# Embedding lookups, pairwise bilinear field interactions, and a three-layer MLP

A Trainium2 kernel in raw Bass, and a series of changes to it. Each change is traced through the code, then its result is given.

The batch of 2048 is taken in four chunks of 512. For each of 32 fields the gpsimd queue gathers embedding rows into a ring of four `rows` slots, the scalar engine duplicates them, and the tensor engine transposes them into `xt_ps`; scalar and vector engines then split each field into `x_high` and `x_low`. The 128 entries of `UNITS` are contracted with `kw` into `t_ps`, multiplied by the partner fields into `prod`, and summed over the embedding axis with `sel` matmuls into `z_ps`, from which `copy_z` and the sync queue carry them to `z_dram`. `EVENTS` and `SUMS_AT` fix one issue order of units, field preparations and sums for the scalar, vector and tensor engines, and counting semaphores with thresholds per chunk order the engines against each other. After the last chunk the three dense layers run with most of their operands laid over `kw`.

## The inputs

The reference program's inputs, by name, type and shape:

~~~text
dense_ctx: float32 [2048, 16]
ids: int32 [2048, 32]
tbl_0: float32 [1000, 64]
tbl_1: float32 [1000, 64]
tbl_2: float32 [1250, 64]
tbl_3: float32 [12500, 64]
tbl_4: float32 [1250, 64]
tbl_5: float32 [125000, 64]
tbl_6: float32 [125000, 64]
tbl_7: float32 [12500, 64]
tbl_8: float32 [12500, 64]
tbl_9: float32 [1250, 64]
tbl_10: float32 [1000, 64]
tbl_11: float32 [1250, 64]
tbl_12: float32 [1250, 64]
tbl_13: float32 [1250, 64]
tbl_14: float32 [12500, 64]
tbl_15: float32 [125000, 64]
tbl_16: float32 [1250, 64]
tbl_17: float32 [1250, 64]
tbl_18: float32 [1250, 64]
tbl_19: float32 [1000, 64]
tbl_20: float32 [1000, 64]
tbl_21: float32 [12500, 64]
tbl_22: float32 [12500, 64]
tbl_23: float32 [1000, 64]
tbl_24: float32 [12500, 64]
tbl_25: float32 [1000, 64]
tbl_26: float32 [1250, 64]
tbl_27: float32 [1250, 64]
tbl_28: float32 [1250, 64]
tbl_29: float32 [1250, 64]
tbl_30: float32 [1250, 64]
tbl_31: float32 [1250, 64]
W_top1: float32 [512, 512]
b_top1: float32 [512]
W_top2: float32 [512, 256]
b_top2: float32 [256]
W_top3: float32 [256, 1]
L0_rec_kernel: float32 [64, 496, 64]
~~~

## The kernel

This version passes the check below.

~~~python
from contextlib import ExitStack
import concourse.bass as bass
from concourse import mybir
F32 = mybir.dt.float32
F32R = mybir.dt.float32r
I32 = mybir.dt.int32
ALU = mybir.AluOpType
ACT = mybir.ActivationFunctionType
P = 128
BATCH, FIELDS, E = 2048, 32, 64
PAIRS = FIELDS * (FIELDS - 1) // 2
DENSE, H1, H2 = 16, 512, 256
CHUNK = 512
CHUNKS = BATCH // CHUNK
SUBS = CHUNK // P
GROUPS = FIELDS // 2
ROW_SLOTS = 4
SPLIT_SLOTS = 4
PROD_SLOTS = 3
STAGE_SLOTS = 3
STAGE_UNITS = 2
AHEAD = 4
DOUBLED_AHEAD = 2
KT = H1 // P
OT = H1 // P
HT = H2 // P
SEL_ROWS = 32
LAST_ROWS = SEL_ROWS - DENSE // 4
def plan_units():
    units = []
    for g in range(1, GROUPS):
        if g % 2:
            units.append(("diag", g // 2))
        units += [("full", a, g) for a in range(g)]
    return units
UNITS = plan_units()
NU = len(UNITS)
STAGES = NU // STAGE_UNITS
UNIT_AT = {u: n for n, u in enumerate(UNITS)}
def sum_plan():
    return [(n, x) for n, u in enumerate(UNITS) for x in range(1 if u[0] == "diag" else 2)]
SUMS = sum_plan()
PER_TILE = 4 * SEL_ROWS // 2
def pairs_of(n, x):
    u = UNITS[n]
    if u[0] == "diag":
        return [(4 * u[1], 4 * u[1] + 1), (4 * u[1] + 2, 4 * u[1] + 3)]
    return [(2 * u[1], 2 * u[2] + x), (2 * u[1] + 1, 2 * u[2] + x)]
def last_unit_of(f):
    if f == 0:
        return None
    return UNIT_AT[("diag", f // 4)] if f % 4 == 1 else UNIT_AT[("full", f // 2 - 1, f // 2)]
def plan_events():
    events = []
    for g in range(1, GROUPS):
        mine = [("unit", n) for n, u in enumerate(UNITS) if (u[0] == "diag" and 2 * u[1] + 1 == g) or
                (u[0] == "full" and u[2] == g)]
        mine.insert(1 if g < GROUPS - 1 else 3, ("prep", 2 * g + 2))
        mine.insert(3 if g < GROUPS - 1 else 6, ("prep", 2 * g + 3))
        events += mine
    return events + [("prep", FIELDS + f) for f in range(2, AHEAD)]
EVENTS = plan_events()
def plan_sums_at():
    at, issued = [], 0
    for kind, n in EVENTS:
        ready = sum(s[0] <= n - 2 for s in SUMS) if kind == "unit" else 0
        todo = []
        while ready - issued >= 4:
            todo += range(issued, issued + 4)
            issued += 4
        if kind == "unit" and issued < sum(s[0] <= n - PROD_SLOTS for s in SUMS):
            todo += range(issued, ready)
            issued = ready
        at.append(todo)
    return at, list(range(issued, len(SUMS)))
SUMS_AT, SUMS_LEFT = plan_sums_at()
def stage_target(n):
    return min(STAGES, 6 + 2 * n)
FIRST_STAGES = 6
STAGE_COLS = STAGE_UNITS * 2 * P
GROUP_OF = [2 * u[1] + 1 if u[0] == "diag" else u[2] for u in UNITS]
Z_LOADS = 5
MLP_LOADS = 2 + 4 + (CHUNKS - 1) * Z_LOADS
def tower_kernel(nc, ids, dense_t, k_units, w1, b1, w2, b2, w3, tables, y_out):
    ctx = ExitStack()
    with ctx:
        def sb(name, shape, dt=F32):
            return ctx.enter_context(nc.sbuf_tensor(name, shape, dt))
        def ps(name, shape):
            return ctx.enter_context(nc.psum_tensor(name, shape, F32))
        def sem(name):
            return ctx.enter_context(nc.semaphore(name))
        kw_at = -(-nc.sbuf_base // 32) * 32
        kw = sb("kw", [P, NU * 2 * P], F32R)
        x_pair = sb("x_pair", [P, GROUPS - 1, CHUNK])
        x_diag = sb("x_diag", [P, CHUNK])
        x_high = sb("x_high", [P, SPLIT_SLOTS, CHUNK], F32R)
        x_low = sb("x_low", [P, SPLIT_SLOTS, CHUNK], F32R)
        prod = sb("prod", [P, PROD_SLOTS, 2, CHUNK])
        rows = sb("rows", [P, ROW_SLOTS, SUBS, 2, E])
        z_out = sb("z_out", [P, CHUNK])
        k_raw = sb("k_raw", [P, STAGE_SLOTS, STAGE_UNITS * 2 * P])
        idx = sb("idx", [P, 2, FIELDS // 2 * SUBS], I32)
        ident = sb("ident", [P, P])
        sel = sb("sel", [P, 2 * SEL_ROWS])
        b1_sb = sb("b1_sb", [P, OT])
        b2_sb = sb("b2_sb", [P, HT])
        w3_sb = sb("w3_sb", [P, HT])
        taken = [kw_at]
        def over_kw(name, shape):
            t = nc.alloc_sbuf_tensor_at(name, shape, F32, offset=taken[0])
            n = 4
            for d in shape[1:]:
                n *= d
            taken[0] += n
            return t
        z_in = over_kw("z_in", [P, CHUNKS, KT, CHUNK])
        w1_sb = over_kw("w1_sb", [P, KT, H1])
        w2_sb = over_kw("w2_sb", [P, OT, H2])
        units_under_loads = -(-(taken[0] - kw_at) // (2 * P * 4))
        h1_sb = over_kw("h1_sb", [P, OT, CHUNK])
        h2_sb = over_kw("h2_sb", [P, HT, CHUNK])
        y_sb = over_kw("y_sb", [1, BATCH])
        assert taken[0] - kw_at <= NU * 2 * P * 4
        z_dram = nc.dram_tensor("z_scratch", [CHUNKS, KT, P, CHUNK], F32, kind="Internal").ap()
        t_ps = [ps(f"t_ps{i}", [P, 2, CHUNK]) for i in range(2)]
        z_ps = [ps(f"z_ps{i}", [P, CHUNK]) for i in range(2)]
        xt_ps = [ps(f"xt_ps{i}", [P, CHUNK]) for i in range(2)]
        idx_landed = [sem(f"idx_landed{i}") for i in range(2)]
        rows_landed = [sem(f"rows_landed{i}") for i in range(ROW_SLOTS)]
        k_landed = [sem(f"k_landed{i}") for i in range(STAGE_SLOTS)]
        small_landed = sem("small_landed")
        zeros_set = sem("zeros_set")
        ident_set = sem("ident_set")
        sel_zeros_set = sem("sel_zeros_set")
        sel_set = sem("sel_set")
        field_turn = sem("field_turn")
        rows_doubled = sem("rows_doubled")
        xt_ready = sem("xt_ready")
        x_copied = sem("x_copied")
        x_ready = sem("x_ready")
        k_high = sem("k_high")
        k_ready = sem("k_ready")
        t_ready = sem("t_ready")
        prod_ready = sem("prod_ready")
        prod_used = sem("prod_used")
        z_copied = sem("z_copied")
        z_stored = sem("z_stored")
        mlp_landed = sem("mlp_landed")
        z_last_landed = sem("z_last_landed")
        h1_summed = sem("h1_summed")
        h1_ready = sem("h1_ready")
        h2_summed = sem("h2_summed")
        h2_ready = sem("h2_ready")
        y_summed = sem("y_summed")
        y_ready = sem("y_ready")
        y_stored = sem("y_stored")
        block = ctx.enter_context(nc.Block())
        @block.sync
        def _(sp):
            def load_idx(c, half):
                sp.dma_start(idx[:, half, :], ids[c, half]).then_inc(idx_landed[half], 16)
            for half in range(2):
                load_idx(0, half)
            for s in range(STAGES):
                slot = s % STAGE_SLOTS
                if s >= STAGE_SLOTS:
                    sp.wait_ge(k_ready, s - STAGE_SLOTS + 1)
                src = k_units[:, s * STAGE_UNITS * 2 * P:(s + 1) * STAGE_UNITS * 2 * P]
                for half in range(2):
                    sp.dma_start(k_raw[64 * half:64 * half + 64, slot, :], src).then_inc(k_landed[slot], 16)
                if s == 4:
                    sp.dma_start(b1_sb[:, :], b1).then_inc(small_landed, 16)
                    sp.dma_start(b2_sb[:, :], b2).then_inc(small_landed, 16)
                    sp.dma_start(w3_sb[:, :], w3).then_inc(small_landed, 16)
            def store_z(c, k):
                sp.wait_ge(z_copied, c * KT + k + 1)
                sp.dma_start(z_dram[c, k], z_out[:, :]).then_inc(z_stored, 16)
            def next_idx(c, half):
                sp.wait_ge(rows_doubled, c * FIELDS + (half + 1) * (FIELDS // 2))
                load_idx(c + 1, half)
            def load_z(c, landed):
                sp.dma_start(z_in[:, c, 0:KT - 1, :], z_dram[c, 0:KT - 1].rearrange("k p b -> p k b")
                             ).then_inc(landed, 16)
                for q in range(4):
                    own = slice(SEL_ROWS * q, SEL_ROWS * q + LAST_ROWS)
                    sp.dma_start(z_in[own, c, KT - 1, :], z_dram[c, KT - 1, own, :]).then_inc(landed, 16)
            with sp.Fori(0, CHUNKS - 1) as c:
                store_z(c, 0)
                next_idx(c, 0)
                store_z(c, 1)
                store_z(c, 2)
                next_idx(c, 1)
                store_z(c, 3)
            store_z(CHUNKS - 1, 0)
            next_idx(CHUNKS - 1, 0)
            store_z(CHUNKS - 1, 1)
            sp.wait_ge(t_ready, (CHUNKS - 1) * NU + units_under_loads)
            sp.wait_ge(z_stored, (CHUNKS - 1) * KT * 16)
            sp.dma_start(w1_sb[:, :, :], w1).then_inc(mlp_landed, 16)
            sp.dma_start(w2_sb[:, :, :], w2).then_inc(mlp_landed, 16)
            for q in range(4):
                sp.dma_start(z_in[SEL_ROWS * q + LAST_ROWS:SEL_ROWS * (q + 1), :, KT - 1, :],
                             dense_t[q * (DENSE // 4):(q + 1) * (DENSE // 4), :].rearrange("d (c b) -> d c b", c=CHUNKS)
                             ).then_inc(mlp_landed, 16)
            for c in range(CHUNKS - 1):
                load_z(c, mlp_landed)
            store_z(CHUNKS - 1, 2)
            store_z(CHUNKS - 1, 3)
            sp.wait_ge(z_stored, CHUNKS * KT * 16)
            load_z(CHUNKS - 1, z_last_landed)
            sp.wait_ge(y_ready, CHUNKS)
            sp.dma_start(y_out, y_sb[:, :]).then_inc(y_stored, 16)
            sp.wait_ge(y_stored, 16)
        @block.gpsimd
        def _(pool):
            nc.gpsimd.memset(ident[:, :], 0.0).then_inc(zeros_set, 1)
            pool.wait_ge(zeros_set, 1)
            nc.gpsimd.affine_select(out=ident[:, :], in_=ident[:, :], compare_op=ALU.not_equal, fill=1.0,
                                    base=0, pattern=[[-1, P]], channel_multiplier=1).then_inc(ident_set, 1)
            def gather(c, f, first):
                half, at = f // (FIELDS // 2), f % (FIELDS // 2)
                if at == 0:
                    pool.wait_ge(idx_landed[half], c * 16 + 16)
                if not first or f >= ROW_SLOTS:
                    pool.wait_ge(xt_ready, c * FIELDS + f - ROW_SLOTS + 1)
                pool.sem_inc(field_turn, 1)
                for t in range(SUBS):
                    nc.gpsimd.indirect_dma_start(
                        out=rows[:, f % ROW_SLOTS, t, 0, :], out_offset=None, in_=tables[f],
                        in_offset=bass.IndirectOffsetOnAxis(ap=idx[:, half, at * SUBS + t:at * SUBS + t + 1], axis=0),
                    ).then_inc(rows_landed[f % ROW_SLOTS], 16)
            for f in range(FIELDS):
                gather(0, f, True)
            with pool.Fori(1, CHUNKS) as c:
                for f in range(FIELDS):
                    gather(c, f, False)
            for f in range(AHEAD + DOUBLED_AHEAD):
                gather(CHUNKS, f, False)
        @block.scalar
        def _(act):
            def double_rows(c, f):
                gathers = (c * (FIELDS // ROW_SLOTS) + f // ROW_SLOTS + 1) * SUBS
                act.wait_ge(rows_landed[f % ROW_SLOTS], gathers * 16)
                nc.scalar.activation(rows[:, f % ROW_SLOTS, :, 1, :], rows[:, f % ROW_SLOTS, :, 0, :],
                                     ACT.Copy).then_inc(rows_doubled, 1)
            def split_high(s):
                act.wait_ge(k_landed[s % STAGE_SLOTS], 32 * (s // STAGE_SLOTS + 1))
                nc.scalar.activation(kw[:, s * STAGE_COLS:(s + 1) * STAGE_COLS], k_raw[:, s % STAGE_SLOTS, :],
                                     ACT.Copy).then_inc(k_high, 1)
            def copy_field(c, f):
                act.wait_ge(xt_ready, c * FIELDS + f + 1)
                xt, g = xt_ps[f % 2], f % FIELDS // 2
                if f >= SPLIT_SLOTS and f != SPLIT_SLOTS:
                    act.wait_ge(t_ready, c * NU + last_unit_of(f - SPLIT_SLOTS) + 1)
                if f % 2 == 0:
                    side = slice(64, 128) if f % 4 else slice(0, 64)
                    if f >= 4:
                        act.wait_ge(prod_ready, c * NU + UNIT_AT[("diag", f // 4 - 1)] + 1)
                    nc.scalar.activation(x_diag[side, :], xt[side, :], ACT.Copy)
                if g < GROUPS - 1:
                    side = slice(64, 128) if f % 2 else slice(0, 64)
                    if f >= FIELDS:
                        act.wait_ge(prod_ready, c * NU + UNIT_AT[("full", g, GROUPS - 1)] + 1)
                    nc.scalar.activation(x_pair[side, g, :], xt[side, :], ACT.Copy)
                nc.scalar.activation(x_high[:, f % SPLIT_SLOTS, :], xt[:, :], ACT.Copy).then_inc(x_copied, 1)
            def copy_z(c, k, first):
                last_sum = min((k + 1) * PER_TILE, len(SUMS)) - 1
                act.wait_ge(prod_used, c * NU + SUMS[last_sum][0] + 1)
                if not first or k >= 1:
                    act.wait_ge(z_stored, (c * KT + k) * 16)
                nc.scalar.activation(z_out[:, :], z_ps[k % 2][:, :], ACT.Copy).then_inc(z_copied, 1)
            def chunk(c, first):
                staged, issued, copied = FIRST_STAGES, 0, 0
                for todo, (kind, n) in zip(SUMS_AT, EVENTS):
                    if kind == "unit":
                        while first and staged < stage_target(n):
                            split_high(staged)
                            staged += 1
                    else:
                        copy_field(c, n)
                        double_rows(c, n + DOUBLED_AHEAD)
                    if copied < (issued - 1) // PER_TILE:
                        copy_z(c, copied, first)
                        copied += 1
                    issued += len(todo)
                for k in range(copied, KT):
                    copy_z(c, k, first)
            for f in range(DOUBLED_AHEAD):
                double_rows(0, f)
            for s in range(FIRST_STAGES):
                split_high(s)
            for f in range(AHEAD):
                copy_field(0, f)
                double_rows(0, f + DOUBLED_AHEAD)
            chunk(0, True)
            with act.Fori(1, CHUNKS) as c:
                chunk(c, False)
            def relu_1(n, first):
                for o in range(OT):
                    act.wait_ge(h1_summed, n * OT + o + 1)
                    if not first and o == 0:
                        act.wait_ge(h2_summed, n * HT)
                    nc.scalar.activation(h1_sb[:, o, :], t_ps[o // 2][:, o % 2, :], ACT.Relu,
                                         bias=b1_sb[:, o:o + 1]).then_inc(h1_ready, 1)
            def relu_2(n, first):
                for o in range(HT):
                    act.wait_ge(h2_summed, n * HT + o + 1)
                    if not first and o == 0:
                        act.wait_ge(y_summed, n)
                    nc.scalar.activation(h2_sb[:, o, :], z_ps[o][:, :], ACT.Relu,
                                         bias=b2_sb[:, o:o + 1]).then_inc(h2_ready, 1)
            act.wait_ge(small_landed, 48)
            relu_1(0, True)
            relu_2(0, True)
            with act.Fori(1, CHUNKS - 1) as n:
                relu_1(n, False)
                relu_2(n, False)
            relu_1(CHUNKS - 1, False)
            relu_2(CHUNKS - 1, False)
        @block.vector
        def _(dve):
            def split_low(s):
                cols = slice(s * STAGE_COLS, (s + 1) * STAGE_COLS)
                dve.wait_ge(k_high, s + 1)
                nc.vector.tensor_tensor(kw[64:128, cols], k_raw[64:128, s % STAGE_SLOTS, :],
                                        kw[64:128, cols].bitcast(F32), ALU.subtract).then_inc(k_ready, 1)
            def low_part(c, f):
                dve.wait_ge(x_copied, c * FIELDS + f + 1)
                slot = f % SPLIT_SLOTS
                nc.vector.tensor_tensor(x_low[:, slot, :], xt_ps[f % 2][:, :], x_high[:, slot, :].bitcast(F32),
                                        ALU.subtract).then_inc(x_ready, 1)
            def multiply(c, n, first):
                dve.wait_ge(t_ready, c * NU + n + 1)
                if n >= PROD_SLOTS:
                    dve.wait_ge(prod_used, c * NU + n - PROD_SLOTS + 1)
                elif not first:
                    dve.wait_ge(prod_used, c * NU)
                if UNITS[n][0] == "diag":
                    nc.vector.tensor_tensor(prod[:, n % PROD_SLOTS, 0, :], t_ps[n % 2][:, 0, :], x_diag[:, :],
                                            ALU.mult).then_inc(prod_ready, 1)
                else:
                    x_i = x_pair[:, UNITS[n][1]:UNITS[n][1] + 1, :].to_broadcast([P, 2, CHUNK])
                    nc.vector.tensor_tensor(prod[:, n % PROD_SLOTS, :, :], t_ps[n % 2][:, :, :], x_i,
                                            ALU.mult).then_inc(prod_ready, 1)
            def chunk(c, first):
                staged = FIRST_STAGES
                for kind, n in EVENTS:
                    if kind == "unit":
                        while first and staged < stage_target(n):
                            split_low(staged)
                            staged += 1
                        multiply(c, n, first)
                    else:
                        low_part(c, n)
            nc.vector.memset(sel[:, :], 0.0).then_inc(sel_zeros_set, 1)
            dve.wait_ge(sel_zeros_set, 1)
            nc.vector.memset(sel[0:64, SEL_ROWS - 2:SEL_ROWS - 1], 1.0).then_inc(sel_set, 1)
            nc.vector.memset(sel[64:128, SEL_ROWS - 1:SEL_ROWS], 1.0).then_inc(sel_set, 1)
            for s in range(FIRST_STAGES):
                split_low(s)
            for f in range(AHEAD):
                low_part(0, f)
            chunk(0, True)
            with dve.Fori(1, CHUNKS) as c:
                chunk(c, False)
            with dve.Fori(0, CHUNKS) as n:
                dve.wait_ge(y_summed, n + 1)
                nc.vector.tensor_copy(y_sb[0:1, bass.ds(n * CHUNK, CHUNK)], xt_ps[0][0:1, :]).then_inc(y_ready, 1)
        @block.tensor
        def _(pe):
            def transpose(c, f, first):
                pe.wait_ge(rows_doubled, c * FIELDS + f + 1)
                if not first or f >= 2:
                    pe.wait_ge(x_ready, c * FIELDS + f - 1)
                for t in range(SUBS):
                    last = nc.tensor.transpose(xt_ps[f % 2][:, t * P:(t + 1) * P],
                                               rows[:, f % ROW_SLOTS, t, :, :].rearrange("p a e -> p (a e)"),
                                               ident[:, :])
                last.then_inc(xt_ready, 1)
            def contract(c, n, first):
                u = UNITS[n]
                if not first or n >= 2:
                    pe.wait_ge(prod_ready, c * NU + n - 1)
                if n == 0 or GROUP_OF[n] != GROUP_OF[n - 1]:
                    pe.wait_ge(x_ready, c * FIELDS + 2 * GROUP_OF[n] + 2)
                if first and n % STAGE_UNITS == 0:
                    pe.wait_ge(k_ready, n // STAGE_UNITS + 1)
                for x in range(2):
                    k_part = kw[:, (2 * n + x) * P:(2 * n + x + 1) * P]
                    diag = u[0] == "diag"
                    out = t_ps[n % 2][:, 0 if diag else x, :]
                    slot = (4 * u[1] + 1 + 2 * x if diag else 2 * u[2] + x) % SPLIT_SLOTS
                    nc.tensor.matmul(out, k_part, x_high[:, slot, :], start=not (diag and x), stop=False)
                    last = nc.tensor.matmul(out, k_part, x_low[:, slot, :], start=False, stop=not (diag and not x))
                last.then_inc(t_ready, 1)
            def sum_over_e(c, m, first):
                n, x = SUMS[m]
                k, q, r = m // PER_TILE, m % 4, m % PER_TILE // 4
                if m % PER_TILE == 0 and not (first and k < 2):
                    pe.wait_ge(z_copied, c * KT + k - 1)
                if x == 0:
                    pe.wait_ge(prod_ready, c * NU + n + 1)
                mm = nc.tensor.matmul(z_ps[k % 2][SEL_ROWS * q:SEL_ROWS * (q + 1), :],
                                      sel[:, SEL_ROWS - 2 - 2 * r:2 * SEL_ROWS - 2 - 2 * r], prod[:, n % PROD_SLOTS, x, :],
                                      start=r == 0, stop=m + 4 >= len(SUMS) or r == PER_TILE // 4 - 1)
                if m == len(SUMS) - 1 or SUMS[m + 1][0] != n:
                    mm.then_inc(prod_used, 1)
            def chunk(c, first):
                for todo, (kind, n) in zip(SUMS_AT, EVENTS):
                    if kind == "unit":
                        contract(c, n, first)
                    else:
                        transpose(c, n, first)
                    for m in todo:
                        sum_over_e(c, m, first)
                for m in SUMS_LEFT:
                    sum_over_e(c, m, first)
            pe.wait_ge(ident_set, 1)
            pe.wait_ge(sel_set, 2)
            for f in range(AHEAD):
                transpose(0, f, True)
            chunk(0, True)
            with pe.Fori(1, CHUNKS) as c:
                chunk(c, False)
            def layer_1(n, first):
                for o in range(OT):
                    if not first:
                        pe.wait_ge(h1_ready, (n - 1) * OT + o + 1)
                    for k in range(KT):
                        last = nc.tensor.matmul(t_ps[o // 2][:, o % 2, :], w1_sb[:, k, o * P:(o + 1) * P],
                                                z_in[:, n, k, :], start=k == 0, stop=k == KT - 1)
                    last.then_inc(h1_summed, 1)
            def layer_2(n, first):
                pe.wait_ge(h1_ready, (n + 1) * OT)
                for o in range(HT):
                    if not first:
                        pe.wait_ge(h2_ready, (n - 1) * HT + o + 1)
                    for k in range(OT):
                        last = nc.tensor.matmul(z_ps[o][:, :], w2_sb[:, k, o * P:(o + 1) * P], h1_sb[:, k, :],
                                                start=k == 0, stop=k == OT - 1)
                    last.then_inc(h2_summed, 1)
            def layer_3(n, first):
                pe.wait_ge(h2_ready, (n + 1) * HT)
                if not first:
                    pe.wait_ge(y_ready, n)
                for k in range(HT):
                    last = nc.tensor.matmul(xt_ps[0][0:1, :], w3_sb[:, k:k + 1], h2_sb[:, k, :],
                                            start=k == 0, stop=k == HT - 1)
                last.then_inc(y_summed, 1)
            pe.wait_ge(mlp_landed, 16 * MLP_LOADS)
            pe.wait_ge(z_copied, CHUNKS * KT)
            pe.wait_ge(x_ready, CHUNKS * FIELDS + AHEAD)
            pe.wait_ge(small_landed, 48)
            layer_1(0, True)
            layer_1(1, False)
            layer_2(0, True)
            layer_3(0, True)
            with pe.Fori(2, CHUNKS - 1) as n:
                layer_1(n, False)
                layer_2(n - 1, False)
                layer_3(n - 1, False)
            pe.wait_ge(z_last_landed, 16 * Z_LOADS)
            layer_1(CHUNKS - 1, False)
            for n in range(CHUNKS - 2, CHUNKS):
                layer_2(n, False)
                layer_3(n, False)
def kernel(**inputs):
    import numpy as np
    import concourse.bacc as bacc
    from concourse.bass_utils import run_bass_kernel_spmd
    ids = np.asarray(inputs["ids"])
    by_chunk = ids.reshape(CHUNKS, SUBS, P, 2, FIELDS // 2).transpose(0, 3, 2, 4, 1)
    by_chunk = by_chunk.reshape(CHUNKS, 2, P, FIELDS // 2 * SUBS)
    by_chunk = np.concatenate([by_chunk, by_chunk[:1]], axis=0)
    pair_at = {}
    for n, (i, j) in enumerate(zip(*np.triu_indices(FIELDS, k=1))):
        pair_at[int(i), int(j)] = n
    k = np.asarray(inputs["L0_rec_kernel"])
    k_units = np.zeros((E, NU, 2, 2, E), k.dtype)
    for n, u in enumerate(UNITS):
        if u[0] == "diag":
            for x, pair in enumerate(pairs_of(n, 0)):
                k_units[:, n, x, x] = k[:, pair_at[pair]]
        else:
            for x in range(2):
                for y, pair in enumerate(pairs_of(n, x)):
                    k_units[:, n, x, y] = k[:, pair_at[pair]]
    w1 = np.asarray(inputs["W_top1"])
    order = np.zeros((KT, 4, SEL_ROWS), np.int64)
    for m, (n, x) in enumerate(SUMS):
        for y, pair in enumerate(pairs_of(n, x)):
            order[m // PER_TILE, m % 4, 2 * (m % PER_TILE // 4) + y] = pair_at[pair]
    order[KT - 1, :, LAST_ROWS:] = PAIRS + np.arange(DENSE).reshape(4, DENSE // 4)
    def tiles(a, n):
        return np.ascontiguousarray(a.reshape(n, P, -1).transpose(1, 0, 2))
    arrays = {
        "ids": by_chunk,
        "dense_t": np.asarray(inputs["dense_ctx"]).T,
        "k_units": k_units.reshape(E, NU * 2 * P),
        "w1": tiles(w1[order.reshape(-1)], KT),
        "b1": np.asarray(inputs["b_top1"]).reshape(OT, P).T,
        "w2": tiles(np.asarray(inputs["W_top2"]), OT),
        "b2": np.asarray(inputs["b_top2"]).reshape(HT, P).T,
        "w3": np.asarray(inputs["W_top3"]).reshape(HT, P).T,
    }
    arrays |= {f"tbl_{f}": np.asarray(inputs[f"tbl_{f}"]) for f in range(FIELDS)}
    arrays = {name: np.ascontiguousarray(a) for name, a in arrays.items()}
    nc = bacc.Bacc("TRN2", target_bir_lowering=False, num_devices=1)
    ap = {name: nc.dram_tensor(f"{name}_dram", a.shape, mybir.dt.from_np(a.dtype), kind="ExternalInput").ap()
          for name, a in arrays.items()}
    y = nc.dram_tensor("y_dram", (1, BATCH), F32, kind="ExternalOutput").ap()
    tower_kernel(nc, ap["ids"], ap["dense_t"], ap["k_units"], ap["w1"], ap["b1"], ap["w2"], ap["b2"], ap["w3"],
                 [ap[f"tbl_{f}"] for f in range(FIELDS)], y)
    r = run_bass_kernel_spmd(nc, [{f"{name}_dram": a for name, a in arrays.items()}], core_ids=[0])
    return r.results[0]["y_dram"].reshape(BATCH, 1)
~~~

## The check

Each version is built for the chip and then run in the instruction-level simulator with its race detector on. The run must end, and the outputs must be finite and agree with the reference within bounds. A version can fail by a data race (a PSUM bank conflict among them), a semaphore race, a deadlock, NaN or inf, wrong values, a read of memory that it has not written, or a refusal by the build. The simulator fills memory that was never written with NaN and refuses most reads of bytes that still belong to an earlier tile.

## Change 1, to the kernel above

~~~diff
--- before.py
+++ after.py
@@ -16,11 +16,12 @@
 GROUPS = FIELDS // 2
 ROW_SLOTS = 4
 SPLIT_SLOTS = 4
-PROD_SLOTS = 3
+PROD_SLOTS = 4
 STAGE_SLOTS = 3
 STAGE_UNITS = 2
-AHEAD = 4
+AHEAD = 5
 DOUBLED_AHEAD = 2
+EARLY_FIELDS = 11
 KT = H1 // P
 OT = H1 // P
 HT = H2 // P
@@ -47,18 +48,20 @@
         return [(4 * u[1], 4 * u[1] + 1), (4 * u[1] + 2, 4 * u[1] + 3)]
     return [(2 * u[1], 2 * u[2] + x), (2 * u[1] + 1, 2 * u[2] + x)]
 def last_unit_of(f):
-    if f == 0:
-        return None
+    if f % FIELDS == 0:
+        return -1
     return UNIT_AT[("diag", f // 4)] if f % 4 == 1 else UNIT_AT[("full", f // 2 - 1, f // 2)]
 def plan_events():
-    events = []
-    for g in range(1, GROUPS):
-        mine = [("unit", n) for n, u in enumerate(UNITS) if (u[0] == "diag" and 2 * u[1] + 1 == g) or
-                (u[0] == "full" and u[2] == g)]
-        mine.insert(1 if g < GROUPS - 1 else 3, ("prep", 2 * g + 2))
-        mine.insert(3 if g < GROUPS - 1 else 6, ("prep", 2 * g + 3))
-        events += mine
-    return events + [("prep", FIELDS + f) for f in range(2, AHEAD)]
+    events, f = [], AHEAD
+    for n in range(NU):
+        events.append(("unit", n))
+        due = last_unit_of(f - SPLIT_SLOTS) + (1 if f > EARLY_FIELDS else 0)
+        if f < FIELDS + AHEAD and due <= n and not late_pair(f, n):
+            events.append(("prep", f))
+            f += 1
+    return events + [("prep", f) for f in range(f, FIELDS + AHEAD)]
+def late_pair(f, n):
+    return f >= FIELDS and n <= UNIT_AT[("full", (f - FIELDS) // 2, GROUPS - 1)] + 1
 EVENTS = plan_events()
 def plan_sums_at():
     at, issued = [], 0
@@ -68,7 +71,7 @@
         while ready - issued >= 4:
             todo += range(issued, issued + 4)
             issued += 4
-        if kind == "unit" and issued < sum(s[0] <= n - PROD_SLOTS for s in SUMS):
+        if kind == "unit" and issued < sum(s[0] <= n - PROD_SLOTS + 1 for s in SUMS):
             todo += range(issued, ready)
             issued = ready
         at.append(todo)
@@ -98,7 +101,7 @@
         x_low = sb("x_low", [P, SPLIT_SLOTS, CHUNK], F32R)
         prod = sb("prod", [P, PROD_SLOTS, 2, CHUNK])
         rows = sb("rows", [P, ROW_SLOTS, SUBS, 2, E])
-        z_out = sb("z_out", [P, CHUNK])
+        k_raw_at = -(-nc.sbuf_base // 32) * 32
         k_raw = sb("k_raw", [P, STAGE_SLOTS, STAGE_UNITS * 2 * P])
         idx = sb("idx", [P, 2, FIELDS // 2 * SUBS], I32)
         ident = sb("ident", [P, P])
@@ -106,6 +109,7 @@
         b1_sb = sb("b1_sb", [P, OT])
         b2_sb = sb("b2_sb", [P, HT])
         w3_sb = sb("w3_sb", [P, HT])
+        z_out = nc.alloc_sbuf_tensor_at("z_out", [P, CHUNK], F32, offset=k_raw_at)
         taken = [kw_at]
         def over_kw(name, shape):
             t = nc.alloc_sbuf_tensor_at(name, shape, F32, offset=taken[0])
@@ -251,22 +255,28 @@
             def copy_field(c, f):
                 act.wait_ge(xt_ready, c * FIELDS + f + 1)
                 xt, g = xt_ps[f % 2], f % FIELDS // 2
-                if f >= SPLIT_SLOTS and f != SPLIT_SLOTS:
+                if f % 4 == 2:
+                    if f >= AHEAD:
+                        act.wait_ge(prod_ready, c * NU + UNIT_AT[("diag", f // 4 - 1)] + 1)
+                    act.wait_ge(x_copied, c * FIELDS + f - 1)
+                    nc.scalar.activation(x_diag[0:64, :], x_pair[0:64, g - 1, :], ACT.Copy)
+                    nc.scalar.activation(x_diag[64:128, :], xt[64:128, :], ACT.Copy)
+                side = slice(64, 128) if f % 2 else slice(0, 64)
+                if f >= FIELDS:
+                    act.wait_ge(prod_ready, c * NU + UNIT_AT[("full", g, GROUPS - 1)] + 1)
+                if f % FIELDS == 0:
+                    nc.scalar.activation(x_pair[side, g, :], xt[side, :], ACT.Copy).then_inc(x_copied, 1)
+                    return
+                if g < GROUPS - 1:
+                    nc.scalar.activation(x_pair[side, g, :], xt[side, :], ACT.Copy)
+                if f >= AHEAD and (f - SPLIT_SLOTS) % FIELDS:
                     act.wait_ge(t_ready, c * NU + last_unit_of(f - SPLIT_SLOTS) + 1)
-                if f % 2 == 0:
-                    side = slice(64, 128) if f % 4 else slice(0, 64)
-                    if f >= 4:
-                        act.wait_ge(prod_ready, c * NU + UNIT_AT[("diag", f // 4 - 1)] + 1)
-                    nc.scalar.activation(x_diag[side, :], xt[side, :], ACT.Copy)
-                if g < GROUPS - 1:
-                    side = slice(64, 128) if f % 2 else slice(0, 64)
-                    if f >= FIELDS:
-                        act.wait_ge(prod_ready, c * NU + UNIT_AT[("full", g, GROUPS - 1)] + 1)
-                    nc.scalar.activation(x_pair[side, g, :], xt[side, :], ACT.Copy)
                 nc.scalar.activation(x_high[:, f % SPLIT_SLOTS, :], xt[:, :], ACT.Copy).then_inc(x_copied, 1)
             def copy_z(c, k, first):
                 last_sum = min((k + 1) * PER_TILE, len(SUMS)) - 1
                 act.wait_ge(prod_used, c * NU + SUMS[last_sum][0] + 1)
+                if first and k == 0:
+                    act.wait_ge(k_ready, STAGES)
                 if not first or k >= 1:
                     act.wait_ge(z_stored, (c * KT + k) * 16)
                 nc.scalar.activation(z_out[:, :], z_ps[k % 2][:, :], ACT.Copy).then_inc(z_copied, 1)
@@ -327,6 +337,9 @@
                                         kw[64:128, cols].bitcast(F32), ALU.subtract).then_inc(k_ready, 1)
             def low_part(c, f):
                 dve.wait_ge(x_copied, c * FIELDS + f + 1)
+                if f % FIELDS == 0:
+                    dve.sem_inc(x_ready, 1)
+                    return
                 slot = f % SPLIT_SLOTS
                 nc.vector.tensor_tensor(x_low[:, slot, :], xt_ps[f % 2][:, :], x_high[:, slot, :].bitcast(F32),
                                         ALU.subtract).then_inc(x_ready, 1)
~~~

This change deepens `prod` to four slots, raises `AHEAD` to five, generates `plan_events` from slot-release points, overlays `z_out` on `k_raw`, and skips the split of field 0. Two things are to be checked: whether every wait under the new event order is met by work issued earlier on the other engines, and whether the first write of `z_out` follows the last read of `k_raw`.

`plan_events` starts at f = 5 and emits fields 5 to 36, 32 per chunk. Fields 6 and 7 follow units 1 and 2; group 3 opens at unit 4 and waits for `x_ready` at 8. Fields 30 and 31 follow units 98 and 99, ahead of group 15 at unit 112. No field stands before unit `last_unit_of(f - SPLIT_SLOTS)`, so each `t_ready` wait in `copy_field` names a `contract` already issued. Field 32 follows unit 115, and its `prod_ready` wait of 114 names `multiply` of unit 113. Field 0 still adds one to `x_copied` and `x_ready`. After unit n's `contract`, the sums through unit n − 3 are out, which is what `multiply` n + 1 needs. Every wait looks back.

`z_out` covers 2,048 bytes, slot 0 of `k_raw`; stage 63 is that slot's last. The first `copy_z` waits for `k_ready` at 64, hence for `split_low(63)`, which itself waited for `split_high(63)`. `stage_target(29)` is 64, while sum 64 belongs to unit 34, so the wait is met before `copy_z` is reached.

Verdict: it passes the check.

Result: the version passed the check.

## Change 2, on top of change 1

~~~diff
--- before.py
+++ after.py
@@ -345,10 +345,8 @@
                                         ALU.subtract).then_inc(x_ready, 1)
             def multiply(c, n, first):
                 dve.wait_ge(t_ready, c * NU + n + 1)
-                if n >= PROD_SLOTS:
+                if not first or n >= PROD_SLOTS:
                     dve.wait_ge(prod_used, c * NU + n - PROD_SLOTS + 1)
-                elif not first:
-                    dve.wait_ge(prod_used, c * NU)
                 if UNITS[n][0] == "diag":
                     nc.vector.tensor_tensor(prod[:, n % PROD_SLOTS, 0, :], t_ps[n % 2][:, 0, :], x_diag[:, :],
                                             ALU.mult).then_inc(prod_ready, 1)
~~~

This change makes `multiply` in later chunks wait for `prod_used` at `c * NU + n - PROD_SLOTS + 1` for every unit, replacing the wait for the whole previous chunk. Two things are to be checked: whether that threshold covers the unit that last held slot `n % PROD_SLOTS` across the chunk boundary, and whether the tensor engine issues the sums behind it without needing that `multiply`.

`NU` is 128 and `PROD_SLOTS` is 4, so 128 % 4 = 0 and slots continue evenly across a chunk boundary. `sum_over_e` increments `prod_used` once per unit, on that unit's last sum. For n = 0 the threshold is c × 128 − 3, which is met once units 0 to 124 of the chunk before are summed, and unit 124 last held slot 0. For n = 1, 2 and 3 it reaches units 125, 126 and 127, the last holders of slots 1, 2 and 3. Each threshold names exactly the slot's previous reader.

At unit 127 the ready sums end with unit 125, so `SUMS_LEFT` carries the four sums of units 126 and 127. The tensor engine issues them at the end of `chunk`, in front of `contract(c, 0)`. Their wait is `prod_ready` up to c × 128, raised by `multiply` of unit 127 in the earlier chunk, which precedes the new `multiply` on the vector queue. No sum behind the threshold needs the product that waits for it.

Verdict: it passes the check.

Result: the version passed the check.

## Change 3, on top of change 2

~~~diff
--- before.py
+++ after.py
@@ -275,8 +275,6 @@
             def copy_z(c, k, first):
                 last_sum = min((k + 1) * PER_TILE, len(SUMS)) - 1
                 act.wait_ge(prod_used, c * NU + SUMS[last_sum][0] + 1)
-                if first and k == 0:
-                    act.wait_ge(k_ready, STAGES)
                 if not first or k >= 1:
                     act.wait_ge(z_stored, (c * KT + k) * 16)
                 nc.scalar.activation(z_out[:, :], z_ps[k % 2][:, :], ACT.Copy).then_inc(z_copied, 1)
~~~

This change removes the wait for `k_ready` at `STAGES` before the first `copy_z` writes `z_out`, which lies over slot 0 of `k_raw`. Two things are to be checked: whether the `prod_used` wait orders the last `split_low` read of that slot before the write, and whether the last load and `split_high` of that slot precede the write.

`z_out` takes 512 × 4 = 2,048 bytes at `k_raw_at`, exactly slot 0 of `k_raw`, and stage 63 is the last with `s % STAGE_SLOTS` equal to 0. Units 0 to 33 include four diagonal ones, so they give 2 × 34 − 4 = 64 sums; `SUMS[63]` belongs to unit 33, and the first `copy_z` waits for `prod_used` at 34. Unit 33's sums waited for `prod_ready` at 34, from `multiply(0, 33)`. Since `stage_target(29)` is 64, `split_low(63)` stands in front of `multiply(0, 29)`. The vector queue is strict FIFO, so the low split has read its slot before that fifth `multiply` behind it completes.

`split_low(63)` waits for `k_high` at 64, the increment of `split_high(63)`. That one waits for `k_landed[0]` at 32 × 22 = 704, and slot 0 receives 22 stages of two loads at 16 each, also 704. No stage follows 63. Load, high split, low split, product and sum form one chain in front of the write.

Verdict: it passes the check.

Result: the version passed the check.

## Change 4, to the kernel above

~~~diff
--- before.py
+++ after.py
@@ -332,10 +332,8 @@
                                         ALU.subtract).then_inc(x_ready, 1)
             def multiply(c, n, first):
                 dve.wait_ge(t_ready, c * NU + n + 1)
-                if n >= PROD_SLOTS:
+                if not first or n >= PROD_SLOTS:
                     dve.wait_ge(prod_used, c * NU + n - PROD_SLOTS + 1)
-                elif not first:
-                    dve.wait_ge(prod_used, c * NU)
                 if UNITS[n][0] == "diag":
                     nc.vector.tensor_tensor(prod[:, n % PROD_SLOTS, 0, :], t_ps[n % 2][:, 0, :], x_diag[:, :],
                                             ALU.mult).then_inc(prod_ready, 1)
~~~

This change gives `multiply` in later chunks one `prod_used` threshold, `c * NU + n - PROD_SLOTS + 1`, for every unit, where the first units previously waited for the whole preceding chunk. Two things are to be checked: whether the threshold covers the previous chunk's unit that last held `prod` slot `n % PROD_SLOTS`, and whether the sums it waits for are issued independently of that `multiply`.

`PROD_SLOTS` is 3 and `NU` is 128, so slot 0 was last held by unit 126 and slot 1 by unit 127. For n = 0 the threshold c × 128 − 2 covers units through 125, for n = 1 through 126, for n = 2 through 127. By count alone only slot 2, last held by unit 125, is covered. The line in front, `dve.wait_ge(t_ready, c * NU + n + 1)`, covers the rest: it needs `contract(c, 0)` complete, and the tensor engine issues that after every `sum_over_e` of `SUMS_LEFT`. The Trainium skill's page "TensorE: Matmul & The Clock Gate" states that matmuls start and complete in program order, so all readers of slots 0 and 1 have finished.

The sums behind the threshold belong to the earlier chunk. The last of them wait for `prod_ready` at c × 128, which is raised by `multiply` of unit 127, ahead of `multiply(c, 0)` on the vector queue. For n from 3 upward the threshold is unchanged. No sum depends on the product that waits for it.

Verdict: it passes the check.

Result: the version passed the check.

## Change 5, on top of change 2

~~~diff
--- before.py
+++ after.py
@@ -48,20 +48,18 @@
         return [(4 * u[1], 4 * u[1] + 1), (4 * u[1] + 2, 4 * u[1] + 3)]
     return [(2 * u[1], 2 * u[2] + x), (2 * u[1] + 1, 2 * u[2] + x)]
 def last_unit_of(f):
-    if f % FIELDS == 0:
-        return -1
+    if f == 0:
+        return None
     return UNIT_AT[("diag", f // 4)] if f % 4 == 1 else UNIT_AT[("full", f // 2 - 1, f // 2)]
 def plan_events():
-    events, f = [], AHEAD
-    for n in range(NU):
-        events.append(("unit", n))
-        due = last_unit_of(f - SPLIT_SLOTS) + (1 if f > EARLY_FIELDS else 0)
-        if f < FIELDS + AHEAD and due <= n and not late_pair(f, n):
-            events.append(("prep", f))
-            f += 1
-    return events + [("prep", f) for f in range(f, FIELDS + AHEAD)]
-def late_pair(f, n):
-    return f >= FIELDS and n <= UNIT_AT[("full", (f - FIELDS) // 2, GROUPS - 1)] + 1
+    events = []
+    for g in range(1, GROUPS):
+        mine = [("unit", n) for n, u in enumerate(UNITS) if (u[0] == "diag" and 2 * u[1] + 1 == g) or
+                (u[0] == "full" and u[2] == g)]
+        mine.insert(1 if g < GROUPS - 1 else 3, ("prep", 2 * g + 2))
+        mine.insert(3 if g < GROUPS - 1 else 6, ("prep", 2 * g + 3))
+        events += mine
+    return events + [("prep", FIELDS + f) for f in range(2, AHEAD)]
 EVENTS = plan_events()
 def plan_sums_at():
     at, issued = [], 0
~~~

This change restores the per-group `plan_events` and the earlier `last_unit_of` while keeping `AHEAD` at 5 and the newer `copy_field`. Two things are to be checked: whether the prologue and the events prepare each field once, so that `xt_ready`, `x_ready` and `rows_doubled` advance by `FIELDS` per chunk, and whether each `transpose` finds its own field in its `rows` slot.

The prologue runs `for f in range(AHEAD)`, fields 0 to 4. The restored list's first preparation is `("prep", 2 * g + 2)` at g = 1, field 4, and the list ends with `FIELDS + f` for f = 2 to 4, fields 34 to 36. That makes 33 preparations per chunk where every threshold steps by 32, and field 4 is prepared twice in chunk 0.

`gather(0, 8)` writes `rows` slot 8 % 4 = 0 once `xt_ready` reaches 8 − 4 + 1 = 5, a count that the five prologue transposes supply. From then on slot 0 belongs to field 8. The tensor engine's second event, right after `contract(0, 0)`, is `transpose(0, 4)` once more. It waits for `rows_doubled` at 5 and `x_ready` at 3, both already met by the prologue, and neither count speaks of field 8's rows. Its matmuls read slot 0 while the four gathers of field 8 write it, with nothing between them. This is a data race on `rows`, and it comes before the surplus counts reach a chunk boundary.

Verdict: it fails with a data race.

Result: the version failed with a data race.

~~~text
RaceCondition: Single-core race (core 0)
READ(rows) without proper synchronization with prior op WRITE(rows) that updates rows_landed0 to 144, but this READ only waited on rows_landed0 >= 128. The prior op is SDMA packets on SWDGE queue 0 (qPoolDynamic) engines 0,1,2,3,4,5,6,7,8,9,10,11,12,13,14,15 (#32 on engine 0).
Prior Instruction I-476 :  PL DMACopy out=[dt.float32@rows_set:[[2048, 128], [1, 64]]] in=[dt.float32@tbl_8_dram_set:[[64, 12500], [1, 64]], dt.int32@idx_set+32:[[128, 128], [1, 1]], R[Pool_last_index_474]] queue=qPoolDynamic mode=Copy oob_is_err=True cce_op=AluOpType.bypass single_packet=False ant_dge_precooked=False  update:S[rows_landed0]+=16
[cut]
~~~
